# A change to a kernel

A Trainium2 kernel in raw Bass. Each change is traced through the code before it is run; then its result is given, and at the end why.

## The inputs

From the reference program:

~~~python
kernel_name = 'mk_prb_d4_jaxref_r8_4963f0'
~~~

The reference program's inputs, by name, type and shape:

~~~text
L0_attn_hidden_states: float32 [2, 2048, 128]
L0_attn_in_proj_w: float32 [128, 512]
L0_attn_conv_w: float32 [256, 4]
L0_attn_conv_b: float32 [256]
L0_attn_x_proj_w: float32 [256, 96]
L0_attn_dt_proj_w: float32 [64, 256]
L0_attn_dt_proj_b: float32 [256]
L0_attn_dt_ln_w: float32 [64]
L0_attn_b_ln_w: float32 [16]
L0_attn_c_ln_w: float32 [16]
L0_attn_A_log: float32 [256, 16]
L0_attn_D_skip: float32 [256]
L0_attn_out_proj_w: float32 [256, 128]
L0_attn_input_ln_w: float32 [128]
L0_attn_pre_moe_ln_w: float32 [128]
L0_attn_gate_w: float32 [128, 512]
L0_attn_up_w: float32 [128, 512]
L0_attn_down_w: float32 [512, 128]
L0_ffn_gate_w: float32 [32, 128]
L0_ffn_expert_gate: float32 [32, 64, 128]
L0_ffn_expert_up: float32 [32, 64, 128]
L0_ffn_expert_down: float32 [32, 128, 64]
L0_ffn_shared_gate_w: float32 [64, 128]
L0_ffn_shared_up_w: float32 [64, 128]
L0_ffn_shared_down_w: float32 [128, 64]
L1_attn_attention_mask: int32 [4, 512]
L1_attn_Wk: float32 [128, 128]
L1_attn_bk: float32 [128]
L1_attn_Wka: float32 [128, 128]
L1_attn_bka: float32 [128]
L1_attn_Wv: float32 [128, 128]
L1_attn_bv: float32 [128]
L1_attn_gamma: float32 [128]
L1_attn_beta: float32 [128]
L1_ffn_router_w: float32 [128, 4]
L1_ffn_router_b: float32 [4]
L1_ffn_load_balancer: float32 [4]
L1_ffn_sw_w1: float32 [128, 512]
L1_ffn_sw_w3: float32 [128, 512]
L1_ffn_sw_w2: float32 [512, 128]
L1_ffn_me_eq_w: float32 [128, 128]
L1_ffn_me_eq_b: float32 [128]
L1_ffn_me_wv: float32 [128, 128]
L1_ffn_me_bv: float32 [128]
L1_ffn_me_wo: float32 [128, 128]
L1_ffn_me_bo: float32 [128]
L1_ffn_me_c1w: float32 [128, 256]
L1_ffn_me_c1b: float32 [256]
L1_ffn_me_c2w: float32 [256, 128]
L1_ffn_me_c2b: float32 [128]
L1_ffn_ce_syn_w: float32 [128, 128]
L1_ffn_ce_syn_b: float32 [128]
L1_ffn_ce_wv: float32 [128, 128]
L1_ffn_ce_bv: float32 [128]
L1_ffn_ce_wo: float32 [128, 128]
L1_ffn_ce_bo: float32 [128]
L1_ffn_ce_n1g: float32 [128]
L1_ffn_ce_n1b: float32 [128]
L1_ffn_ce_f1w: float32 [128, 256]
L1_ffn_ce_f1b: float32 [256]
L1_ffn_ce_f2w: float32 [256, 128]
L1_ffn_ce_f2b: float32 [128]
L1_ffn_ce_n2g: float32 [128]
L1_ffn_ce_n2b: float32 [128]
L1_ffn_ce_gen_w: float32 [128, 128]
L1_ffn_ce_gen_b: float32 [128]
L1_ffn_ml_w1: float32 [128, 512]
L1_ffn_ml_b1: float32 [512]
L1_ffn_ml_w2: float32 [512, 128]
L1_ffn_ml_b2: float32 [128]
L2_attn_qkv_w: float32 [384, 128]
L2_attn_proj_w: float32 [128, 128]
L2_attn_proj_b: float32 [128]
L2_attn_curvature: float32 [1, 4, 1, 1]
L2_ffn_weight: float32 [128, 128]
L3_attn_Wq: float32 [128, 128]
L3_attn_bq: float32 [128]
L3_attn_Wk: float32 [128, 128]
L3_attn_bk: float32 [128]
L3_attn_Wv: float32 [128, 128]
L3_attn_bv: float32 [128]
L3_attn_Wo: float32 [128, 128]
L3_attn_bo: float32 [128]
L3_ffn_Wq: float32 [128, 512]
L3_ffn_Wkv: float32 [128, 1024]
L3_ffn_Ws: float32 [128, 8]
L3_ffn_Wo: float32 [8, 64, 128]
L3_ffn_bo: float32 [8, 128]
~~~

## The kernel

This version passes the check below. Parts that the changes do not touch are left out, as marked.

~~~python
from contextlib import ExitStack, contextmanager
import numpy as np
import concourse.bass as bass
from concourse import mybir
F32 = mybir.dt.float32
BF16 = mybir.dt.bfloat16
ALU = mybir.AluOpType
ACT = mybir.ActivationFunctionType
AX = mybir.AxisListType
B, S, D = 2, 2048, 128
T = B * S
CH = 512
NC = T // CH
CPB = S // CH
NT = T // 128
# ... lines 16 to 19 left out
        self.at, n = {}, 0
# ... lines 21 to 72 left out
    def ps(self, name, shape, dt=F32):
        return self.stack.enter_context(self.nc.psum_tensor(f"{self.name}_{name}", shape, dt))
    def sem(self, name):
        self.sems.append(self.nc.alloc_semaphore(f"{self.name}_{name}"))
        return self.sems[-1]
def wait(eng, sem, value, alone=None):
    eng.wait_ge(sem, value)
    if alone is not None:
        eng.sem_inc(alone, 1)
class Steps:
    def __init__(self, eng, sem):
        self.eng, self.sem, self.base, self.k = eng, sem, 0, 0
# ... lines 85 to 111 left out
        ps = sc.ps("ps", [128, NC * CH])
# ... lines 113 to 155 left out
def linear(nc, name, jobs):
    with Scope(nc, name) as sc:
        ps = sc.ps("ps", [128, NC * CH])
        ready, act_done, dve_done = sc.sem("ready"), sc.sem("act_done"), sc.sem("dve_done")
        counts = {"act": 0, "dve": 0}
        before = []
# ... lines 162 to 167 left out
        def place(job, b, k):
# ... lines 169 to 213 left out
def expert_blocks(nc, name, src, blocks, weights, dst, resid, bias=None):
# ... lines 215 to 217 left out
    with Scope(nc, name) as sc:
# ... lines 219 to 224 left out
        with nc.Block() as block:
            @block.tensor
            def _(pe):
# ... lines 228 to 233 left out
                with pe.Fori(0, NC) as c:
                    for j, blk in enumerate(blocks):
# ... lines 236 to 238 left out
                        if blk.get("up") is not None:
                            last = pe.matmul(u_ps[0:m[j], j % 2, :], blk["up"], cols(src, c), start=True, stop=True)
                        if blk.get("sel") is not None:
                            last = pe.matmul(w_ps[0:m[j], j % 2, :], blk["sel"], cols(weights, c), start=True, stop=True)
# ... lines 243 to 340 left out
def selective_scan(nc, dt, xs, zs, bc, bc_sel, A, D_skip, ident):
    NSEG = S // SEG
    with Scope(nc, "scan") as sc:
# ... lines 344 to 354 left out
        alone, pool_waits = sc.sem("dve_waits"), sc.sem("pool_waits")
# ... lines 356 to 506 left out
def router_logits(pe, ps, src, w, n, biases=None, ones=None):
    for t in range(NT):
        out = ps[:, t * n:(t + 1) * n]
        last = not biases
        mm = pe.matmul(out, src[:, t * 128:(t + 1) * 128], w, start=True, stop=last)
# ... lines 512 to 528 left out
        ps = sc.ps("ps", [128, T], BF16)
# ... lines 530 to 551 left out
def route_groups(nc, src, router, tri, w):
    groups, kept, k = 8, 4, 8
    with Scope(nc, "route0") as sc:
        score, work = sc.sb("score", [128, NT, NE0]), sc.sb("work", [128, NT, NE0])
# ... lines 556 to 558 left out
        ps = sc.ps("ps", [128, NT * NE0])
        own, logits_ready, scored = sc.sem("dve_step"), sc.sem("logits_ready"), sc.sem("scored")
# ... lines 561 to 623 left out
def route_softmax(nc, src, router, biases, ones_row, tri, w):
    with Scope(nc, "route1") as sc:
# ... lines 626 to 628 left out
        ps = sc.ps("ps", [128, NT * NE1])
        own, logits_ready, shifted, exped = sc.sem("dve_step"), sc.sem("logits_ready"), sc.sem("shifted"), sc.sem("exped")
# ... lines 631 to 698 left out
        ps = sc.ps("ps", [128, 8, CH])
# ... lines 700 to 721 left out
def four_experts(nc, x, xn, C, W, sel, ident_b):
    with Scope(nc, "l1f") as sc:
# ... lines 724 to 728 left out
        def part(name, j):
# ... lines 730 to 748 left out
def token_major(nc, name, src, w, n, dst):
    per = CH // n
    with Scope(nc, name) as sc:
        ps = sc.ps("ps", [128, NT * n])
        made, copied = sc.sem("made"), sc.sem("copied")
# ... lines 754 to 766 left out
def head_inputs(nc, xn, W, cos, sin, jobs):
# ... lines 768 to 771 left out
    with Scope(nc, "hi") as sc:
# ... lines 773 to 779 left out
        def part(tile, n, q):
            j, c = steps_of[n]
            return tile[:, j, q, c * CH:(c + 1) * CH]
        def slot(k, eng_steps):
# ... lines 784 to 786 left out
        with nc.Block() as block:
            @block.tensor
            def _(pe):
                def project(n):
                    j, c = steps_of[n]
                    if n >= 2:
                        pe.wait_ge(rotated, n - 1)
                    pe.matmul(a_ps[:, n % 2, :], jobs[j]["w"], cols(xn, c), start=True, stop=True)
                    pe.matmul(t_ps[:, n % 2, :], jobs[j]["ws"], cols(xn, c), start=True, stop=True).then_inc(projected, 1)
# ... lines 796 to 803 left out
            def _(act):
# ... lines 805 to 821 left out
                def mids(n):
                    act.wait_ge(rested, n + 1)
                    act.activation(part(parts, n, 1), rest[:, n % 4, :], ACT.Copy).then_inc(mid, 1)
                    act.wait_ge(t_rested, n + 1)
                    act.activation(part(t_parts, n, 1), t_rest[:, n % 4, :], ACT.Copy).then_inc(t_mid, 1)
# ... lines 827 to 829 left out
            def _(dve):
# ... lines 831 to 853 left out
                def rests(n):
# ... lines 855 to 857 left out
                    dve.tensor_tensor(rest[:, n % 4, :], a[:, n % 4, :], part(parts, n, 0), ALU.subtract).then_inc(rested, 1)
                def lows(n):
                    dve.wait_ge(mid, n + 1)
                    dve.tensor_tensor(part(parts, n, 2), rest[:, n % 4, :], part(parts, n, 1), ALU.subtract).then_inc(low, 1)
# ... lines 862 to 864 left out
            def _(pool):
                def rests(n):
# ... lines 867 to 869 left out
                    pool.tensor_tensor(t_rest[:, n % 4, :], time[:, n % 4, :], part(t_parts, n, 0), ALU.subtract).then_inc(t_rested, 1)
                def lows(n):
                    pool.wait_ge(t_mid, n + 1)
                    pool.tensor_tensor(part(t_parts, n, 2), t_rest[:, n % 4, :], part(t_parts, n, 1), ALU.subtract).then_inc(t_low, 1)
# ... lines 874 to 890 left out
        ps = sc.ps("ps", [128, 3, 2, 128], BF16)
# ... lines 892 to 922 left out
def load_stacks(sp, q_dst, k_dst, qd, kd, head, b, sem, rows=HD, at=0):
# ... lines 924 to 928 left out
def row_extremes(nc, name, loads, rows, heads, m, op, mask, ident_b):
    with Scope(nc, name) as sc:
        q, k = sc.sb("q", [64 + rows, 2, S], BF16), sc.sb("k", [64 + rows, 2, S], BF16)
        mt = sc.sb("mt", [128, 2, ST])
        ps = sc.ps("ps", [128, 2, S])
        loaded = [sc.sem("loaded0"), sc.sem("loaded1")]
        scored, reduced, kept, alone = sc.sem("scored"), sc.sem("reduced"), sc.sem("kept"), sc.sem("dve_waits")
        n_dma = [0]
        pairs = heads // 2
        with nc.Block() as block:
            @block.sync
            def _(sp):
                with sp.Fori(0, B) as b:
                    with sp.Fori(0, pairs) as hp:
                        for p in range(2):
                            sp.wait_ge(scored, ((b * pairs + hp) * 2 + (p + 1 - 2)) * ST + 2 * ST)
# ... lines 945 to 947 left out
            def _(pe):
                pe.sem_inc(scored, 2 * ST)
                with pe.Fori(0, B * pairs) as hp:
                    for p in range(2):
                        pe.wait_ge(loaded[p], (hp + 1) * (16 * n_dma[0]))
                        for i in range(ST):
                            pe.wait_ge(reduced, (hp * 2 + p) * ST + (i + 1))
                            n = (i + 1) * 128
                            for o in range(0, n, CH):
                                w = min(CH, n - o)
                                diagonal = o + w == n
                                half = slice(64 * (o // CH % 2), 64 * (o // CH % 2) + rows)
# ... lines 960 to 963 left out
                            mm.then_inc(scored, 1)
            @block.vector
            def _(dve):
                dve.sem_inc(reduced, 2)
                with dve.Fori(0, B * pairs) as hp:
                    for p in range(2):
                        for i in range(ST):
                            dve.wait_ge(scored, (hp * 2 + p) * ST + (i + 1 + 2 * ST))
                            n = (i + 1) * 128
                            dve.tensor_reduce(mt[:, p, i:i + 1], ps[:, i % 2, 0:n], AX.X, op).then_inc(reduced, 1)
                        wait(dve, reduced, (hp * 2 + p) * ST + (ST + 2), alone)
                        dve.tensor_copy(m[:, bass.ds((hp * 2 + p) * ST, ST)], mt[:, p, :]).then_inc(kept, 1)
                        wait(dve, kept, hp * 2 + (p + 1), alone)
STEPS = [(qc, st, 128 * max(st - 4 * qc, 0)) for qc in range(CPB) for st in range(4 * qc + 4)]
def causal_pass(nc, name, loads, rows, pairs, head0, values, o_dram, z_dram, mask_b, ident_b, chain=None):
    nh = 2 * len(STEPS)
    SP_RING, P_RING = 3, 4
    with Scope(nc, name) as sc:
        q, k = sc.sb("q", [64 + rows, 2, S], BF16), sc.sb("k", [64 + rows, 2, S], BF16)
        vq = sc.sb("vq", [128, ST, 4, 32])
        P = sc.sb("P", [128, P_RING, 2, CH])
        o_sb = sc.sb("o_sb", [128, S])
        s_ps, o_ps = sc.ps("s_ps", [128, SP_RING, 2, CH]), sc.ps("o_ps", [128, CH])
        loaded, v_ready = sc.sem("loaded"), sc.sem("v_ready")
        scored, exped, summed = sc.sem("scored"), sc.sem("exped"), sc.sem("summed")
        o_copied, o_stored, pool_step = sc.sem("o_copied"), sc.sem("o_stored"), sc.sem("pool_step")
        alone, sp_waits = sc.sem("pool_waits"), sc.sem("sp_waits")
        n_dma = [0]
        ch = chain(sc, P, s_ps) if chain else None
        with nc.Block() as block:
            @block.sync
            def _(sp):
                with sp.Fori(0, pairs) as hp:
# ... lines 997 to 1003 left out
                    wait(sp, o_copied, hp * CPB + (CPB + 1), sp_waits)
# ... lines 1005 to 1011 left out
            def _(pool):
                pool.memset(vq[:, :, :, :], 1.0).then_inc(pool_step, 1)
                pool.wait_ge(pool_step, 1)
                with pool.Fori(0, pairs) as hp:
                    wait(pool, summed, (hp + 1) * nh, alone)
# ... lines 1017 to 1020 left out
            def _(pe):
                pe.sem_inc(summed, nh)
                def score(hp, n):
                    qc, st, lo = STEPS[n // 2]
                    slot = n % SP_RING
                    pe.wait_ge(ch["freed"] if ch else exped, hp * nh + (n + 1 if n >= SP_RING else SP_RING))
                    diagonal = st >= 4 * qc
                    for v in range(2):
                        at = slice(64 * v, 64 * v + rows)
                        mm = pe.matmul(s_ps[:, slot, v, lo:CH], k[at, n % 2, st * 128:(st + 1) * 128],
                                       q[at, n % 2, qc * CH + lo:(qc + 1) * CH], start=True, stop=not diagonal)
                    if diagonal:
                        for v in range(2):
                            mm = pe.matmul(s_ps[:, slot, v, lo:lo + 128], ident_b, mask_b, start=False, stop=True)
                    mm.then_inc(scored, 1)
                def weigh(hp, n):
                    qc, st, lo = STEPS[n // 2]
                    pe.wait_ge(exped, hp * nh + (n + 1 + SP_RING))
                    if st == 0:
                        pe.wait_ge(o_copied, hp * CPB + (qc + 1))
                    for v in range(2):
                        j = 2 * (n % 2) + v
                        mm = pe.matmul(o_ps[32 * j:32 * j + 32, lo:CH], vq[:, st, j, :], P[:, n % P_RING, v, lo:CH],
                                       start=(st == 0), stop=(st == 4 * qc + 3))
                    mm.then_inc(summed, 1)
# ... lines 1046 to 1059 left out
            def _(act):
# ... lines 1061 to 1063 left out
                act.sem_inc(exped, SP_RING)
                with act.Fori(0, pairs) as hp:
                    for n in range(nh):
                        lo = STEPS[n // 2][2]
                        act.wait_ge(scored, hp * nh + (n + 1))
                        act.wait_ge(summed, hp * nh + (n + 1 - P_RING + nh))
                        act.activation(P[:, n % P_RING, :, lo:CH], s_ps[:, n % SP_RING, :, lo:CH], ACT.Exp).then_inc(exped, 1)
            @block.vector
            def _(dve):
                dve.sem_inc(o_copied, 1)
                with dve.Fori(0, pairs) as hp:
                    def collect(qc):
                        dve.wait_ge(summed, hp * nh + (sum(2 * (4 * c + 4) for c in range(qc + 1)) + nh))
# ... lines 1077 to 1131 left out
def hyperbolic(nc, C, W, qd, kd, qtd, ktd, m_hyp, values, o_dram, z_dram, io, ident_b, masks):
# ... lines 1133 to 1137 left out
    with Scope(nc, "hyp") as sc:
# ... lines 1139 to 1155 left out
        def chain(sc2, P, s_ps):
# ... lines 1157 to 1161 left out
            clipped, rooted, added, logged, shifted = (sc2.sem(n) for n in ("clipped", "rooted", "added", "logged", "shifted"))
            cosh_done, scaled = sc2.sem("arccosh"), sc2.sem("scaled")
            own_a, exp_raw = sc2.sem("act_step"), sc2.sem("exp_raw")
            RING = 3
# ... lines 1166 to 1169 left out
            def pe_part(pe, hp, s_ps):
                for qc in range(CPB):
                    for half in range(2):
                        n = qc * 2 + half
                        if n == 0:
                            pe.wait_ge(freed, hp * (2 * len(STEPS)) + RING)
                        if n >= RING:
                            pe.wait_ge(m_done, hp * 8 + (n - RING + 1))
# ... lines 1178 to 1182 left out
            def dve_part(dve, hp, nh, scored, exped, collect):
                for n in range(8):
                    dve.wait_ge(spread, hp * 8 + (n + 1))
                    dve.tensor_copy(mb[:, n // 2, 2 * (n % 2):2 * (n % 2) + 2, :], s_ps[:, n % RING, :, :]).then_inc(m_done, 1)
                dve.wait_ge(m_done, hp * 8 + 8)
                def clip(n):
                    lo = STEPS[n // 2][2]
                    dve.wait_ge(scored, hp * nh + (n + 1))
                    dve.wait_ge(exp_raw, hp * nh + (n + 1))
                    dve.tensor_scalar(a[:, n % 4, :, lo:], s_ps[:, n % RING, :, lo:], least, None, ALU.max).then_inc(freed, 1)
                    dve.wait_ge(freed, hp * nh + (n + 1 + RING))
# ... lines 1194 to 1205 left out
                def shift(n):
                    qc, _, lo = STEPS[n // 2]
                    half = n % 2
                    dve.wait_ge(logged, hp * nh + (n + 1))
                    dve.tensor_tensor(u[:, n % 4, :, lo:], u[:, n % 4, :, lo:], mb[:, qc, 2 * half:2 * half + 2, lo:],
                                      ALU.subtract).then_inc(shifted, 1)
                def hide(n):
                    qc, st, lo = STEPS[n // 2]
                    dve.wait_ge(exp_raw, hp * nh + (n + 5))
                    if st >= 4 * qc:
                        keep = masks["seen"].unsqueeze(1).to_broadcast([128, 2, 128])
                        dve.tensor_tensor(P[:, n % 4, :, lo:lo + 128], P[:, n % 4, :, lo:lo + 128], keep, ALU.mult).then_inc(exped, 1)
                    else:
                        dve.sem_inc(exped, 1)
# ... lines 1220 to 1235 left out
            def act_part(act, pairs, nh, scored, exped, summed):
                act.sem_inc(exped, RING)
                act.sem_inc(freed, RING)
# ... lines 1239 to 1251 left out
                def score(hp, n):
                    lo = STEPS[n // 2][2]
                    at = u[:, n % 4, :, lo:]
                    act.wait_ge(scaled, hp * nh + (n + 1))
                    steps(act.activation(at, at, ACT.Ln))
                    act.activation(at, at, ACT.Exp, scale=-1.0).then_inc(logged, 1)
                def exps(hp, n):
                    lo = STEPS[n // 2][2]
                    act.wait_ge(shifted, hp * nh + (n + 1))
                    act.wait_ge(summed, hp * nh + (n + 1 - 4 + nh))
                    act.activation(P[:, n % 4, :, lo:], u[:, n % 4, :, lo:], ACT.Exp).then_inc(exp_raw, 1)
# ... lines 1263 to 1276 left out
def column_softmax_sums(nc, qd, kd, r_dram):
    NHD, G, RING, E_RING, LAG = B * 16, 8, 3, 12, 10
    HALF = S // 2
    rows = NP * HD
    FIRST, LOOP = 2, 6
    N_LOOP = (NHD - FIRST) // LOOP
    with Scope(nc, "cs") as sc:
        q, k = sc.sb("q", [128, 2, S], BF16), sc.sb("k", [128, 2, S], BF16)
        E = sc.sb("E", [128, E_RING, 2, HALF])
        neg, z = sc.sb("neg", [128, 2, G, 2]), sc.sb("z", [128, 2, G, 2])
# ... lines 1287 to 1289 left out
        s_ps, r_ps = sc.ps("s_ps", [128, RING, HALF]), sc.ps("r_ps", [128, 2, CH])
        loaded, r_stored = [sc.sem("loaded0"), sc.sem("loaded1")], [sc.sem("r_stored0"), sc.sem("r_stored1")]
        scored, maxed, exped = sc.sem("scored"), sc.sem("maxed"), sc.sem("exped")
        gap_ready, gap_exped, w_ready = sc.sem("gap_ready"), sc.sem("gap_exped"), sc.sem("w_ready")
        summed, r_copied, own, cleared = sc.sem("summed"), sc.sem("r_copied"), sc.sem("dve_step"), sc.sem("cleared")
        sp_waits, alone = sc.sem("sp_waits"), sc.sem("dve_waits")
        n_dma = 4 * NP
        class Segment:
# ... lines 1298 to 1305 left out
            def slot(self, t, ring, per_tile=1):
# ... lines 1307 to 1311 left out
        with nc.Block() as block:
            @block.sync
            def _(sp):
                def get(it, p):
                    head = it * 2 + p
                    for base in (0, 64):
                        for slot in range(NP):
                            at = slice(base + slot * HD, base + (slot + 1) * HD)
                            for dst, src, stack in ((q, qd, Q_STACK), (k, kd, K_STACK)):
                                sp.dma_start(dst[at, p, :], src[stack[slot], :, bass.ds(head, 1), :].rearrange("x e n -> x (e n)"))\
# ... lines 1322 to 1329 left out
                with sp.Fori(0, NHD // 2 - 1) as it:
                    for p in range(2):
                        wait(sp, scored, (it * 2 + (p + 1)) * (2 * ST), sp_waits)
# ... lines 1333 to 1339 left out
            def _(pe):
                def score(seg, t, h):
                    p, i, u = (t // ST) % 2, t % ST, 2 * t + h
                    if i == 0 and h == 0:
                        pe.wait_ge(loaded[p], seg.count(8 * n_dma, (t // ST // 2 + 1) * 16 * n_dma))
                    pe.wait_ge(exped, seg.count(2 * ST, u + 1))
                    for c in range(2):
                        half = slice(64 * c, 64 * c + 64)
                        at = slice((2 * h + c) * CH, (2 * h + c + 1) * CH)
                        mm = pe.matmul(s_ps[:, seg.slot(u, RING, 2), c * CH:(c + 1) * CH], k[half, p, i * 128:(i + 1) * 128],
                                       q[half, p, at], start=True, stop=True)
                    mm.then_inc(scored, 1)
                def add_up(seg, t):
# ... lines 1353 to 1356 left out
                    for a in range(4):
                        weight = w[:, g, t % G, a // 2:a // 2 + 1].to_broadcast([128, 32])
                        mm = pe.matmul(r_ps[32 * a:32 * a + 32, t // ST % 2, :], weight,
                                       E[:, seg.slot(t, E_RING), a // 2, (a % 2) * CH:(a % 2 + 1) * CH],
                                       start=(i == 0), stop=(i == ST - 1))
                    mm.then_inc(summed, 1)
                def emit(seg):
                    for t in seg.tiles():
                        score(seg, t, 0)
                        score(seg, t, 1)
# ... lines 1367 to 1369 left out
                last = Segment(N_LOOP - 1, LOOP)
                for t in range(LOOP * ST - LAG, LOOP * ST):
                    add_up(last, t)
            @block.scalar
            def _(act):
                def emit(seg):
                    for t in seg.tiles():
# ... lines 1377 to 1379 left out
                        for h in range(2):
                            u = 2 * t + h
                            act.wait_ge(maxed, seg.count(2 * ST, u + 1))
                            act.activation(E[:, seg.slot(t, E_RING), h, :], s_ps[:, seg.slot(u, RING, 2), :], ACT.Exp,
                                           bias=neg[:, g, j, h:h + 1], accum_out=z[:, g, j, h:h + 1]).then_inc(exped, 1)
# ... lines 1385 to 1389 left out
            def _(dve):
                dve.memset(q[:, :, :], 0.0).then_inc(cleared, 1)
                dve.memset(k[:, :, :], 0.0).then_inc(cleared, 1)
                dve.sem_inc(exped, RING)
# ... lines 1394 to 1397 left out
                def gaps(seg, t):
                    g = (t // G) % 2
                    steps(dve.tensor_reduce(low[:, :, 0], neg[:, g, :, :], AX.X, ALU.min))
                    if seg.it is not None or t >= G:
                        dve.wait_ge(w_ready, seg.count(ST // G, t // G))
                    dve.tensor_tensor(gap[:, :, :], low[:, :, :].to_broadcast([128, G, 2]), neg[:, g, :, :],
                                      ALU.subtract).then_inc(gap_ready, 1)
                def weights(seg, t):
                    g = (t // G) % 2
                    dve.wait_ge(gap_exped, seg.count(ST // G, t // G + 1))
                    steps(dve.tensor_tensor(z[:, g, :, :], z[:, g, :, :], gap[:, :, :], ALU.mult))
                    steps(dve.tensor_reduce(total[:, :, 0], z[:, g, :, :], AX.X, ALU.add))
                    steps(dve.reciprocal(total[:, :, :], total[:, :, :]))
                    if seg.it is not None or t >= 2 * G:
                        dve.wait_ge(summed, seg.count(ST, t // G * G - G))
                    dve.tensor_tensor(w[:, g, :, :], gap[:, :, :], total[:, :, :].to_broadcast([128, G, 2]),
                                      ALU.mult).then_inc(w_ready, 1)
# ... lines 1415 to 1419 left out
                def emit(seg):
                    groups = seg.n * (ST // G)
                    def done():
                        for t in seg.tiles():
                            for h in range(2):
                                u, j, g = 2 * t + h, t % G, (t // G) % 2
                                dve.wait_ge(scored, seg.count(2 * ST, u + 1))
                                dve.tensor_reduce(neg[:, g, j, h:h + 1], s_ps[:, seg.slot(u, RING, 2), :], AX.X, ALU.max,
                                                  negate=True).then_inc(maxed, 1)
                                if j == G - 1 and h == 1:
                                    wait(dve, maxed, seg.count(2 * ST, u + 1), alone)
                                    gaps(seg, t)
                                if j == 1 and h == 0 and (seg.it is not None or t >= G):
                                    weights(seg, t - G)
# ... lines 1434 to 1444 left out
                last = Segment(N_LOOP - 1, LOOP)
                weights(last, LOOP * ST - 1)
                collect(last, LOOP - 1)
def embed_attention(nc, x, xn, C, W, io):
    with Scope(nc, "l3a") as sc:
# ... lines 1450 to 1456 left out
        project_parts(nc, "l3p", xn, [
            (W["W" + n], 1.0, W["b" + n], [(q, g, dram[q, :, :, c, :]) for q in range(3) for c, g in enumerate(groups)])
# ... lines 1459 to 1463 left out
        load(nc, "load_r", [(r[c * HD:(c + 1) * HD, :].rearrange("x (e t) -> x e t", t=128),
                             spread[c].unsqueeze(0).to_broadcast([HD, NT, 128])) for c in range(16)])
        small(nc, "vr", [("dve", lambda e: e.tensor_tensor(a[:, :], a[:, :], r[:, :], ALU.mult))])
        linear(nc, "l3o", [dict(terms=[(W["Wo"], a)], dst=x, by="dve", bias=W["bo"], add=x)])
def route_top3(nc, src, router, tri, s):
    with Scope(nc, "route3") as sc:
        sel, rank = sc.sb("sel", [128, NT, NH3]), sc.sb("rank", [128, NT, NH3])
        gt, eq = (sc.sb(n, [128, NT, NH3, NH3]) for n in ("gt", "eq"))
        ps = sc.ps("ps", [128, NT * NH3])
        own, logits_ready, scored = sc.sem("dve_step"), sc.sem("logits_ready"), sc.sem("scored")
        with nc.Block() as block:
# ... lines 1475 to 1478 left out
            def _(act):
                act.wait_ge(logits_ready, 1)
                act.activation(s.rearrange("p t e -> p (t e)"), ps[:, :], ACT.Sigmoid).then_inc(scored, 1)
            @block.vector
            def _(dve):
                steps = Steps(dve, own)
                dve.wait_ge(scored, 1)
                top_mask(dve, steps, s, sel[:, :, :], TOP3, NH3, tri, gt[:, :, :, :], eq[:, :, :, :], rank[:, :, :])
                steps(dve.tensor_tensor(s, s, sel[:, :, :], ALU.mult))
def start_output(nc, x, s, bo, ident, acc):
    with Scope(nc, "start") as sc:
        sT = sc.sb("sT", [NH3, 2, 4, 128])
        s_ps, a_ps = sc.ps("s_ps", [128, 2, CH]), sc.ps("a_ps", [128, 2, 4, 128])
        turned, turned_sb, added, copied = sc.sem("turned"), sc.sem("turned_sb"), sc.sem("added"), sc.sem("copied")
        with nc.Block() as block:
            @block.tensor
            def _(pe):
                for q in range(NT // 4):
                    if q >= 2:
                        pe.wait_ge(turned_sb, q - 1)
                    for t in range(4):
                        mm = pe.transpose(s_ps[0:NH3, q % 2, t * 128:(t + 1) * 128], s[:, 4 * q + t, :], ident)
                    mm.then_inc(turned, 1)
                    pe.wait_ge(turned_sb, q + 1)
                    if q >= 2:
                        pe.wait_ge(copied, q - 1)
                    for t in range(4):
                        tile = 4 * q + t
                        pe.matmul(a_ps[:, q % 2, t, :], x[:, tile * 128:(tile + 1) * 128], ident, start=True, stop=False)
                        mm = pe.matmul(a_ps[:, q % 2, t, :], sT[:, q % 2, t, :], bo, start=False, stop=True)
                    mm.then_inc(added, 1)
            @block.vector
            def _(dve):
                for q in range(NT // 4):
                    dve.wait_ge(turned, q + 1)
                    if q >= 2:
                        dve.wait_ge(added, q - 1)
                    dve.tensor_copy(sT[:, q % 2, :, :].rearrange("p t n -> p (t n)"), s_ps[0:NH3, q % 2, :]).then_inc(turned_sb, 1)
# ... lines 1517 to 1523 stand in the diff
        v = sc.sb("v", [128, 2, ST, DH3])
        P = sc.sb("P", [128, RING, 2, CH])
        mx, neg = sc.sb("mx", [128, 2, 4, 2]), sc.sb("neg", [128, 2, 4])
        lift = sc.sb("lift", [128, 2, CH])
        ones_f = sc.sb("ones_f", [128, 2])
# ... lines 1529 to 1546 stand in the diff
                emit(it, False, False)
            emit(NH3 - 1, False, True)
        def before(it, quad):
            return (it, quad - 1) if quad else (it - 1, QUADS - 1)
        with nc.Block() as block:
            @block.sync
            def _(sp):
                def get(it, p):
                    at = bass.ds(it * DH3, DH3)
                    for c in range(2):
                        for dst, src in ((q, qd), (k, kd)):
                            sp.dma_start(dst[half(c), p, :], src[at, p * S:(p + 1) * S]).then_inc(loaded[p], 16)
                    sp.dma_start(v[:, p, :, :].rearrange("p t d -> p (t d)"),
                                 vd[bass.ds(it, 1), :, p * ST * DH3:(p + 1) * ST * DH3].rearrange("h p n -> (h p) n")).then_inc(loaded[p], 16)
                get(0, 0)
                get(0, 1)
                with sp.Fori(0, NH3 - 1) as it:
                    for p in range(2):
                        wait(sp, weighed, it * N + (p + 1) * (N // 2), sp_waits)
# ... lines 1566 to 1590 stand in the diff
                    pe.wait_ge(exped, it * N + (g + 1))
                    if u == 0 and not (isinstance(it, int) and it * QUADS + quad == 0):
                        pe.wait_ge(o_copied, it * QUADS + quad)
                    for c in range(2):
                        mm = pe.matmul(o_ps[half(c), :], v[:, p, 2 * u + c, :], P[:, g % RING, c, :], start=(u == 0), stop=(u == UNITS - 1))
                    mm.then_inc(weighed, 1)
                def spread_maxima(it, quad):
                    pe.wait_ge(neg_ready, it * QUADS + (quad + 1))
# ... lines 1599 to 1606 stand in the diff
                        pe.wait_ge(y_added, it * QUADS + quad)
                    else:
                        pe.wait_ge(lifted, it * QUADS + (quad + 2))
                    pe.wait_ge(zs_ready, it * QUADS + (quad + 1))
                    for t in range(4):
                        mm = pe.matmul(x_ps[:, 2 * t:2 * t + 2], zs[:, quad % 2, t * 128:(t + 1) * 128], ones_f[:, :], start=True, stop=True)
                    mm.then_inc(z_ready, 1)
                def project(it, quad):
                    pe.wait_ge(z_read, it * QUADS + (quad + 1))
                    pe.wait_ge(o_copied, it * QUADS + (quad + 1))
                    for t in range(4):
                        mm = pe.matmul(x_ps[:, t * 128:(t + 1) * 128], o_sb[:, quad % 2, t * 128:(t + 1) * 128],
                                       wo2[:, bass.ds(it * 128, 128)], start=True, stop=True)
                    mm.then_inc(y_ready, 1)
# ... lines 1621 to 1650 stand in the diff
                heads(pe, emit)
# ... lines 1652 to 1658 stand in the diff
                    act.activation(lift[:, quad % 2, :], x_ps[:, :], ACT.Copy).then_inc(lifted, 1)
                def copy_o(it, quad):
                    act.wait_ge(weighed, it * N + (quad + 1) * UNITS)
                    if not (isinstance(it, int) and it * QUADS + quad < 2):
                        act.wait_ge(y_ready, it * QUADS + (quad - 1))
                    act.activation(o_sb[:, quad % 2, :], o_ps[:, :], ACT.Copy).then_inc(o_copied, 1)
                def emit(it, first, last):
                    if first:
                        copy_lift(it, 0)
                    for g in range(N):
                        quad, u = g // UNITS, g % UNITS
# ... lines 1670 to 1676 stand in the diff
                heads(act, emit)
            @block.gpsimd
            def _(pool):
                def emit(it, first, last):
                    for g in range(N):
                        quad, u = g // UNITS, g % UNITS
                        if u == 0:
                            continue
                        pool.wait_ge(exped, it * N + (g + 1))
                        if u == 1:
                            if not (first and quad == 0):
                                wait(pool, zs_ready, it * QUADS + quad, pool_waits)
                            pool.tensor_tensor(psum[:, :, :], P[:, (g - 1) % RING, :, :], P[:, g % RING, :, :], ALU.add).then_inc(pooled, 2)
                        else:
                            wait(pool, pooled, it * N + g, pool_waits)
                            pool.tensor_tensor(psum[:, :, :], psum[:, :, :], P[:, g % RING, :, :], ALU.add).then_inc(pooled, 1)
                        if u == UNITS - 1:
                            if not (first and quad < 2):
                                pool.wait_ge(z_ready, it * QUADS + (quad - 1))
                            wait(pool, pooled, it * N + (g + 1), pool_waits)
                            pool.tensor_tensor(zs[:, quad % 2, :], psum[:, 0, :], psum[:, 1, :], ALU.add).then_inc(zs_ready, 1)
                heads(pool, emit)
            @block.vector
            def _(dve):
# ... lines 1701 to 1725 stand in the diff
                    wait(dve, z_read, it * QUADS + (quad + 1), alone)
                    p, first_tile = quad // CPB, (quad // CPB) * ST + (quad % CPB) * 4
                    steps(dve.tensor_tensor(w[:, quad % 2, :].unsqueeze(2), rz[:, :].unsqueeze(2),
                                            s[:, first_tile:first_tile + 4, bass.ds(it, 1)], ALU.mult))
                def add(it, quad):
                    dve.wait_ge(y_ready, it * QUADS + (quad + 1))
                    first_tile = (quad // CPB) * ST + (quad % CPB) * 4
                    for t in range(4):
                        tile = acc[:, first_tile + t, :]
# ... lines 1735 to 1762 stand in the diff
                def counted(it, first, last):
                    steps.base, steps.k = (0, 0) if first else (it * (PER_QUAD * QUADS) - 1, 0)
                    emit(it, first, last)
                heads(dve, counted)
def project_parts(nc, name, xn, jobs):
    n_stores = 16 * len(jobs[0][3])
    with Scope(nc, name) as sc:
        parts = sc.sb("parts", [128, 2, 3, T], BF16)
        rest = sc.sb("rest", [128, 4, CH])
        ps = sc.ps("ps", [128, 4, CH])
        made, high, rested, mid, low = (sc.sem(n) for n in ("made", "high", "rested", "mid", "low"))
        stored = [sc.sem("stored0"), sc.sem("stored1")]
        steps = [(j, c) for j in range(len(jobs)) for c in range(NC)]
        with nc.Block() as block:
            @block.tensor
            def _(pe):
                for n, (j, c) in enumerate(steps):
                    if n >= 4:
                        pe.wait_ge(rested, n - 3)
                    pe.matmul(ps[:, n % 4, :], jobs[j][0], cols(xn, c), start=True, stop=True).then_inc(made, 1)
            @block.scalar
            def _(act):
                def middle(n):
                    j, c = steps[n]
                    act.wait_ge(rested, n + 1)
                    act.activation(parts[:, j % 2, 1, c * CH:(c + 1) * CH], rest[:, n % 4, :], ACT.Copy).then_inc(mid, 1)
                for n, (j, c) in enumerate(steps):
                    if c == 0 and j >= 2:
                        act.wait_ge(stored[j % 2], n_stores * (j // 2))
                    act.wait_ge(made, n + 1)
# ... lines 1793 to 1799 left out
            def _(dve):
                def last(n):
# ... lines 1802 to 1805 left out
                for n, (j, c) in enumerate(steps):
# ... lines 1807 to 1813 left out
                    if n >= 2:
                        last(n - 2)
                last(len(steps) - 2)
                last(len(steps) - 1)
            @block.sync
            def _(sp):
                for j, (_, _, _, stores) in enumerate(jobs):
# ... lines 1821 to 1828 left out
def project_values(nc, xn, w, vd):
    G = 8
    with Scope(nc, "pv") as sc:
        V = sc.sb("V", [128, 2, NH3, G, DH3])
        ps = sc.ps("ps", [128, 4, CH])
        made, copied, stored = sc.sem("made"), sc.sem("copied"), [sc.sem("stored0"), sc.sem("stored1")]
        with nc.Block() as block:
            @block.tensor
            def _(pe):
                for t in range(NT):
                    if t >= 4:
                        pe.wait_ge(copied, t - 3)
                    pe.matmul(ps[:, t % 4, :], xn[:, t * 128:(t + 1) * 128], w, start=True, stop=True).then_inc(made, 1)
            @block.scalar
            def _(act):
                for t in range(NT):
# ... lines 1845 to 1847 left out
                    act.wait_ge(made, t + 1)
# ... lines 1849 to 1858 left out
def project_rows(nc, name, xn, jobs):
    steps = [(j, c) for j in range(len(jobs)) for c in range(NC)]
    with Scope(nc, name) as sc:
        out = sc.sb("out", [128, 2, T])
        ps = sc.ps("ps", [128, 4, CH])
        made, stored = sc.sem("made"), [sc.sem("stored0"), sc.sem("stored1")]
        copied = [sc.sem("act_copied"), sc.sem("dve_copied")]
        with nc.Block() as block:
            @block.tensor
            def _(pe):
                for n, (j, c) in enumerate(steps):
                    if n >= 4:
                        pe.wait_ge(copied[n % 2], n // 2 - 1)
                    pe.matmul(ps[:, n % 4, :], jobs[j][0], cols(xn, c), start=True, stop=True).then_inc(made, 1)
            def copies(eng, which, copy):
                for n, (j, c) in enumerate(steps):
                    if n % 2 == which:
                        if c // 2 == 0 and j >= 2:
                            eng.wait_ge(stored[j % 2], 16 * (j // 2))
                        eng.wait_ge(made, n + 1)
# ... lines 1879 to 1886 left out
            def _(sp):
                for j, (_, _, dram) in enumerate(jobs):
# ... lines 1889 to 1893 left out
def routed_attention(nc, x, xn, C, W, acc):
    with Scope(nc, "l3f") as sc:
# ... lines 1896 to 1903 left out
        start_output(nc, x, s, W["bo3"], C["ident"], acc)
        dense_attention(nc, qd, kd, vd.rearrange("h p t d -> h p (t d)"), s, W["wo2"], C["ident"], acc)
# ... lines 1906 to 2064 left out
~~~

## The check

Each version is built for the chip and then run in the instruction-level simulator with its race detector on. The run must end, and the outputs must be finite and agree with the reference within bounds. A version can fail by a data race, a semaphore race, a deadlock, NaN or inf, wrong values, a read of memory that it has not written, or a refusal by the build. The simulator fills memory that was never written with NaN and refuses most reads of bytes that still belong to an earlier tile.

## Change 1, to the kernel above

~~~diff
--- before.py
+++ after.py
@@ -1517,7 +1517,7 @@
                     dve.wait_ge(added, q + 1)
                     dve.tensor_copy(acc[:, 4 * q:4 * q + 4, :], a_ps[:, q % 2, :, :]).then_inc(copied, 1)
 def dense_attention(nc, qd, kd, vd, s, wo2, ident, acc):
-    QUADS, UNITS, AHEAD, NEXT, RING = 2 * CPB, 8, 12, 2, 8
+    QUADS, UNITS, AHEAD, NEXT, RING, SLOTS = 2 * CPB, 8, 12, 2, 8, 3
     N = QUADS * UNITS
     with Scope(nc, "da") as sc:
         q, k = sc.sb("q", [128, 2, S]), sc.sb("k", [128, 2, S])
@@ -1529,18 +1529,29 @@
         psum, zs = sc.sb("psum", [128, 2, CH]), sc.sb("zs", [128, 2, CH])
         rz, w = sc.sb("rz", [128, 4]), sc.sb("w", [128, 2, 4])
         o_sb = sc.sb("o_sb", [128, 2, CH])
-        m_ps, s_ps = sc.ps("m_ps", [128, 2, CH]), sc.ps("s_ps", [128, 2, 2, CH])
+        s_ps = sc.ps("s_ps", [128, SLOTS, 2, CH])
         o_ps, x_ps = sc.ps("o_ps", [128, CH]), sc.ps("x_ps", [128, CH])
         loaded, cleared = [sc.sem("loaded0"), sc.sem("loaded1")], sc.sem("cleared")
-        max_scored, max_reduced = sc.sem("max_scored"), sc.sem("max_reduced")
         neg_ready, spread, lifted = sc.sem("neg_ready"), sc.sem("spread"), sc.sem("lifted")
-        scored, shifted, exped, weighed, pooled = sc.sem("scored"), sc.sem("shifted"), sc.sem("exped"), sc.sem("weighed"), sc.sem("pooled")
+        scored, taken, exped, weighed, pooled = sc.sem("scored"), sc.sem("taken"), sc.sem("exped"), sc.sem("weighed"), sc.sem("pooled")
         zs_ready, z_ready, z_read = sc.sem("zs_ready"), sc.sem("z_ready"), sc.sem("z_read")
         o_copied, y_ready, y_added = sc.sem("o_copied"), sc.sem("y_ready"), sc.sem("y_added")
         own, alone, sp_waits, pool_waits = sc.sem("dve_step"), sc.sem("dve_waits"), sc.sem("sp_waits"), sc.sem("pool_waits")
         N_DMA = 5
         def half(c):
             return slice(64 * c, 64 * c + 64)
+        def units(last):
+            every = [[("max", g + AHEAD), ("exp", g + NEXT), ("exp", g + NEXT + 1), ("max", g + AHEAD + 1)] for g in range(0, N, 2)]
+            return [[u for u in step if u[1] < N or not last] for step in every]
+        START = [("max", g) for g in range(AHEAD)] + [("exp", g) for g in range(NEXT)]
+        PER = sum(len(step) for step in units(False))
+        PLACE = {u: n for n, u in enumerate(u for step in units(False) for u in step)}
+        def made_by(it, kind, g):
+            if (kind, g) in PLACE:
+                return it * PER + (len(START) + PLACE[kind, g] + 1)
+            if isinstance(it, int) and it == 0:
+                return START.index((kind, g)) + 1
+            return it * PER + (len(START) + PLACE[kind, g + N] - PER + 1)
         def heads(eng, emit):
             emit(0, True, False)
             with eng.Fori(1, NH3 - 1) as it:
@@ -1566,25 +1577,22 @@
                         get(it + 1, p)
             @block.tensor
             def _(pe):
-                def maxima(it, g):
-                    p, quad, i, h = g // (N // 2), g // UNITS, g % UNITS // 2, g % 2
-                    if g % (N // 2) == 0:
+                def scores(it, n, kind, g, slot):
+                    it, g = (it, g) if g < N else (it + 1, g - N)
+                    p, quad = g // (N // 2), g // UNITS
+                    if kind == "max" and g % (N // 2) == 0:
                         pe.wait_ge(loaded[p], (it + 1) * (16 * N_DMA))
-                    if not (isinstance(it, int) and it * N + g == 0):
-                        pe.wait_ge(max_reduced, it * N + g)
-                    tile = (quad % CPB) * 4 + i
+                    if not (isinstance(n, int) and n < SLOTS):
+                        pe.wait_ge(taken, n - (SLOTS - 1))
                     for c in range(2):
-                        mm = pe.matmul(m_ps[:, c, :], q[half(c), p, tile * 128:(tile + 1) * 128],
-                                       k[half(c), p, (2 * h + c) * CH:(2 * h + c + 1) * CH], start=True, stop=True)
-                    mm.then_inc(max_scored, 1)
-                def score(it, g):
-                    p, quad, u = g // (N // 2), g // UNITS, g % UNITS
-                    if not (isinstance(it, int) and it * N + g < 2):
-                        pe.wait_ge(shifted, it * N + (g - 1))
-                    for c in range(2):
-                        kt = 2 * u + c
-                        mm = pe.matmul(s_ps[:, g % 2, c, :], k[half(c), p, kt * 128:(kt + 1) * 128],
-                                       q[half(c), p, (quad % CPB) * CH:(quad % CPB + 1) * CH], start=True, stop=True)
+                        if kind == "max":
+                            tile, part = (quad % CPB) * 4 + g % UNITS // 2, 2 * (g % 2) + c
+                            mm = pe.matmul(s_ps[:, slot, c, :], q[half(c), p, tile * 128:(tile + 1) * 128],
+                                           k[half(c), p, part * CH:(part + 1) * CH], start=True, stop=True)
+                        else:
+                            kt = 2 * (g % UNITS) + c
+                            mm = pe.matmul(s_ps[:, slot, c, :], k[half(c), p, kt * 128:(kt + 1) * 128],
+                                           q[half(c), p, (quad % CPB) * CH:(quad % CPB + 1) * CH], start=True, stop=True)
                     mm.then_inc(scored, 1)
                 def weigh(it, g):
                     p, quad, u = g // (N // 2), g // UNITS, g % UNITS
@@ -1599,8 +1607,7 @@
                     if not (isinstance(it, int) and it * QUADS + quad < 2):
                         pe.wait_ge(y_added, it * QUADS + (quad - 1))
                     for t in range(4):
-                        mm = pe.matmul(x_ps[:, t * 128:(t + 1) * 128], neg[:, quad % 2, t:t + 1].to_broadcast([128, 128]), ident,
-                                       start=True, stop=True)
+                        mm = pe.transpose(x_ps[:, t * 128:(t + 1) * 128], neg[:, quad % 2, t:t + 1].to_broadcast([128, 128]), ident)
                     mm.then_inc(spread, 1)
                 def z_sums(it, quad, last=False):
                     if last:
@@ -1621,30 +1628,26 @@
                 def emit(it, first, last):
                     if first:
                         pe.wait_ge(cleared, 1)
-                        for g in range(AHEAD):
-                            maxima(it, g)
-                            if g == UNITS - 1:
+                        for n, (kind, g) in enumerate(START):
+                            if (kind, g) == ("exp", 0):
                                 spread_maxima(it, 0)
-                        for g in range(NEXT):
-                            score(it, g)
-                    for g in range(N):
+                            scores(it, n, kind, g, n % SLOTS)
+                    n = 0
+                    for g, step in zip(range(0, N, 2), units(last)):
                         quad, u = g // UNITS, g % UNITS
                         lag = not (first and quad == 0)
-                        if u == 5 and not (last and quad == QUADS - 1):
+                        for kind, unit in step:
+                            late = 1 if n < 2 else 0
+                            scores(it, it * PER + (len(START) + n + late), kind, unit, n % SLOTS)
+                            n += 1
+                        weigh(it, g)
+                        weigh(it, g + 1)
+                        if u == 0 and lag:
+                            z_sums(*before(it, quad))
+                        if u == 2 and lag:
+                            project(*before(it, quad))
+                        if u == 4 and not (last and quad == QUADS - 1):
                             spread_maxima(*((it, quad + 1) if quad + 1 < QUADS else (it + 1, 0)))
-                        if g + AHEAD < N:
-                            maxima(it, g + AHEAD)
-                        elif not last:
-                            maxima(it + 1, g + AHEAD - N)
-                        if g + NEXT < N:
-                            score(it, g + NEXT)
-                        elif not last:
-                            score(it + 1, g + NEXT - N)
-                        if u == 1 and lag:
-                            z_sums(*before(it, quad))
-                        if u == 3 and lag:
-                            project(*before(it, quad))
-                        weigh(it, g)
                     if last:
                         z_sums(it, QUADS - 1, True)
                         project(it, QUADS - 1)
@@ -1652,7 +1655,7 @@
             @block.scalar
             def _(act):
                 def exp(it, g):
-                    act.wait_ge(shifted, it * N + (g + 1))
+                    act.wait_ge(taken, made_by(it, "exp", g))
                     act.activation(P[:, g % RING, :, :], P[:, g % RING, :, :], ACT.Exp).then_inc(exped, 1)
                 def copy_lift(it, quad):
                     act.wait_ge(spread, it * QUADS + (quad + 1))
@@ -1670,7 +1673,7 @@
                         exp(it, g)
                         if u == 1 and not (first and quad == 0):
                             copy_o(*before(it, quad))
-                        if u == 6 and not (last and quad == QUADS - 1):
+                        if u == 7 and not (last and quad == QUADS - 1):
                             copy_lift(*((it, quad + 1) if quad + 1 < QUADS else (it + 1, 0)))
                     if last:
                         copy_o(it, QUADS - 1)
@@ -1701,25 +1704,25 @@
                 dve.memset(ones_f[:, :], 1.0).then_inc(cleared, 1)
                 steps = Steps(dve, own)
                 PER_QUAD = 1
-                def maxima(it, g):
-                    dve.wait_ge(max_scored, it * N + (g + 1))
-                    dve.tensor_reduce(mx[:, g // UNITS % 2, g % UNITS // 2, g % 2:g % 2 + 1], m_ps[:, :, :].rearrange("p c n -> p (c n)"), AX.X, ALU.max,
-                                      negate=True).then_inc(max_reduced, 1)
-                def join(it, quad):
-                    wait(dve, max_reduced, it * N + (quad + 1) * UNITS, alone)
+                def maxima(it, g, made, slot):
+                    dve.wait_ge(scored, made)
+                    dve.tensor_reduce(mx[:, g // UNITS % 2, g % UNITS // 2, g % 2:g % 2 + 1], s_ps[:, slot, :, :].rearrange("p c n -> p (c n)"),
+                                      AX.X, ALU.max, negate=True).then_inc(taken, 1)
+                def join(it, quad, made):
+                    wait(dve, taken, made, alone)
                     if not (isinstance(it, int) and it * QUADS + quad < 2):
                         dve.wait_ge(spread, it * QUADS + (quad - 1))
                     dve.tensor_reduce(neg[:, quad % 2, :], mx[:, quad % 2, :, :], AX.X, ALU.min).then_inc(neg_ready, 1)
-                def shift(it, g):
+                def shift(it, g, made, slot):
                     quad = g // UNITS
-                    dve.wait_ge(scored, it * N + (g + 1))
+                    dve.wait_ge(scored, made)
                     if g % UNITS == 0:
                         dve.wait_ge(lifted, it * QUADS + (quad + 1))
                     if not (isinstance(it, int) and it * N + g < RING):
                         dve.wait_ge(weighed, it * N + (g - RING + 1))
                         dve.wait_ge(pooled, it * N + (g - RING + 1))
-                    dve.tensor_tensor(P[:, g % RING, :, :], s_ps[:, g % 2, :, :], lift[:, quad % 2, :].unsqueeze(1).to_broadcast([128, 2, CH]),
-                                      ALU.add).then_inc(shifted, 1)
+                    dve.tensor_tensor(P[:, g % RING, :, :], s_ps[:, slot, :, :], lift[:, quad % 2, :].unsqueeze(1).to_broadcast([128, 2, CH]),
+                                      ALU.add).then_inc(taken, 1)
                 def weights(it, quad):
                     dve.wait_ge(z_ready, it * QUADS + (quad + 1))
                     dve.reciprocal(rz[:, :], x_ps[:, 0:8:2]).then_inc(z_read, 1)
@@ -1735,28 +1738,28 @@
                         ins = dve.scalar_tensor_tensor(out=tile, in0=x_ps[:, t * 128:(t + 1) * 128], scalar=w[:, quad % 2, t:t + 1], in1=tile,
                                                        op0=ALU.mult, op1=ALU.add)
                     ins.then_inc(y_added, 1)
+                def take(it, kind, g, made, slot):
+                    it, g = (it, g) if g < N else (it + 1, g - N)
+                    if kind == "max":
+                        maxima(it, g, made, slot)
+                        if g % UNITS == UNITS - 1:
+                            join(it, g // UNITS, made)
+                    else:
+                        shift(it, g, made, slot)
                 def emit(it, first, last):
                     if first:
-                        for g in range(AHEAD):
-                            maxima(it, g)
-                            if g == UNITS - 1:
-                                join(it, 0)
-                        for g in range(NEXT):
-                            shift(it, g)
-                    for g in range(N):
+                        for n, (kind, g) in enumerate(START):
+                            take(it, kind, g, n + 1, n % SLOTS)
+                    n = 0
+                    for g, step in zip(range(0, N, 2), units(last)):
                         quad, u = g // UNITS, g % UNITS
-                        at, m = (it, g + AHEAD) if g + AHEAD < N else (it + 1, g + AHEAD - N)
-                        if not last or g + AHEAD < N:
-                            maxima(at, m)
-                            if m % UNITS == UNITS - 1:
-                                join(at, m // UNITS)
-                        if not last or g + NEXT < N:
-                            shift(*((it, g + NEXT) if g + NEXT < N else (it + 1, g + NEXT - N)))
-                        if not (first and quad == 0):
-                            if u == 2:
-                                weights(*before(it, quad))
-                            if u == 4:
-                                add(*before(it, quad))
+                        if u == 2 and not (first and quad == 0):
+                            weights(*before(it, quad))
+                        if u == 4 and not (first and quad == 0):
+                            add(*before(it, quad))
+                        for kind, unit in step:
+                            take(it, kind, unit, it * PER + (len(START) + n + 1), n % SLOTS)
+                            n += 1
                     if last:
                         weights(it, QUADS - 1)
                         add(it, QUADS - 1)
~~~

### Trace

1. The diff, in order.
- Constants: `SLOTS` = 3 is added. N = QUADS*UNITS = 8*8 = 64.
- PSUM: `m_ps` (2 banks) and `s_ps` (4 banks) become one `s_ps` of SLOTS*2 banks. `o_ps` and `x_ps` stay.
- Semaphores: `max_scored` and `max_reduced` go, and `shifted` is replaced by `taken`.
- New helpers: `units`, `START`, `PER`, `PLACE`, `made_by`.
- PE: `maxima` and `score` merge into `scores`. `spread_maxima` uses `pe.transpose`. `emit` walks pairs of g, and z_sums, project and spread move to u = 0, 2, 4.
- ACT: `exp` waits on `taken` at `made_by`. `copy_lift` moves from u 6 to u 7.
- DVE: `maxima` and `shift` take a count and a slot, `join` a count. `take` dispatches, and weights/add come before the takes of steps u = 2 and 4.

2. PSUM space. `s_ps` is 3*2 = 6 banks of 2 KiB, `o_ps` 1 and `x_ps` 1. That is 8 banks, exactly the 8 per partition. The old sum was also 2+4+1+1 = 8. It fits.

3. Slot rotation. START has 12 + 2 = 14 units, indices 0 to 13, slots n % 3. Indices 11, 12, 13 sit in slots 2, 0, 1. `emit` then sets `n = 0`, so index 14 takes slot 0, 15 slot 1, 16 slot 2. Does the restart overwrite a live slot?
- Index 14 with `late` = 1 passes 15 and waits `taken` >= 15-2 = 13, so index 12, the last in slot 0, is read.
- Index 15 passes 16 and waits 14, so index 13 in slot 1 is read.
- Index 16 waits 14 and needs index 11. Index 17 (slot 0) waits 15 and needs index 14.
- At a head's end, PER = 32*4 = 128 and positions 125, 126, 127 hold slots 2, 0, 1, the same pattern as START's end, so every later head starts alike.

The `late` term closes the restart.

4. DVE side. `take` gets `it * PER + (len(START) + n + 1)`; PE increments `scored` once per unit and DVE increments `taken` once per unit, both in the order of the same `units(last)` list. For it = 0, n = 0 the wait is `scored` >= 15, index 14. `join` waits `taken` at the same `made`, which covers the eight reductions. Counts agree.

5. `spread_maxima`. The transpose writes `in.T @ identity` into `x_ps`, and the input is `neg` broadcast to [128,128]. All data are fp32, as in `start_output`'s transpose. Element [k, m] of the output is neg[m], as the old matmul gave. In START it stands before ("exp", 0), after max 7 was scored, and `join(0, 0)` follows DVE's take of max 7. PE waits for `neg_ready` 1; DVE reaches it without later PE work.

6. Order inside a middle quad q (g = 8q + u).
- PE at u 0: z_sums(q-1) waits `lifted` for quad q, copied after exp(8q-1), and `zs_ready` from Pool, which needs exps up to 8q-1. Available.
- DVE at u 2: weights waits `z_ready` from PE's step u 0. PE at u 2 runs its four scores first. Its first scores need takes of step u 0, already before weights in DVE order. The third needs a take of step u 2, after weights, which needs only z_ready. Then project needs `z_read`. No cycle.
- DVE at u 4: add waits `y_ready` from PE's step u 2.
- PE at u 4: spread(q+1) needs `neg_ready` from max 8q+15, taken in step u 2 (g+13), and `y_added` from add at u 4.
- DVE at u 6 shifts 8q+8 and waits `lifted`. ACT gives it after exp(8q+7), which was shifted in step u 4. That does not depend on step u 6.

7. `x_ps` reuse: z_sums waits on the lift, weights read it, project waits `z_read`, spread waits `y_added`. Each write is behind the last reader. `w` and `rz` keep their order under `steps`, one step per quad.

8. SP reload: `weighed` >= it*64 + 32 covers the exp scores of half 0, each followed on PE by its weigh. The last maxima of half 0 (unit 31) were issued still earlier. No matmul in half 0 of the old head comes after. Matmuls complete in program order, so `weighed` covers them. Closed.

9. ACT's count, first and middle head. `PLACE` has exp keys 2 to 65. In step g the positions are 2g (max), 2g+1 (exp g+2), 2g+2 (exp g+3), 2g+3 (max).
- it = 0: exp 0 waits START.index + 1 = 13, exp 1 waits 14, exp 2 waits 14 + 1 + 1 = 16. Index 15 is exp 2, so count 16 is right.
- it >= 1: exp 0 uses PLACE[exp,64] = 125, so it*128 + 14 + 125 - 128 + 1 = it*128 + 12. DVE took it as (it-1)*128 + 14 + 125 + 1 = it*128 + 12. Equal.

10. ACT's count, last head. `heads` calls `emit(NH3 - 1, False, True)`, so PE and DVE walk `units(True)`, which drops units with number >= 64. `PLACE` was made from `units(False)` and `made_by` has no `last`. Do the two agree? Let base = (NH3-1)*128 + 14.
- Steps g = 0 to 50 are full, since g + 13 = 63 at g = 50: 26 steps, 104 units.
- g = 52: only exp 54 and 55, at real positions 104, 105. Then 56, 57 at 106, 107; 58, 59 at 108, 109; 60, 61 at 110, 111; 62, 63 at 112, 113. `taken` ends at base + 114.
- exp 63 waits PLACE = 2*60+2 = 122, so base + 123. The only increments of `taken` are `maxima` and `shift`; nothing raises it past base + 114. This wait can never pass.

11. Where it stops first.
- exp 54 waits base+106: shift of 55. Available.
- exp 55 waits base+107: shift of 56, scored in step 54 before weigh(54). Available.
- exp 56 (PLACE 109) waits base+110: shift of 59, scored in step 56 before weigh(56). It needs `weighed` of unit 51. Available.
- exp 57 (PLACE 110) waits base+111: shift of 60, real position 110. Its scores are issued in PE step 58, after PE's `weigh(it, 57)` in step 56, which waits `exped` >= it*64 + 58, that is, exp 57.

So ACT waits for DVE's shift 60, DVE waits for PE's scores 60, and PE waits for exp 57. The cycle is closed.

12. The extra waiting only delays ACT, so it makes no race before the stop. Nothing found in steps 2 to 9 fails earlier. The riskiest other place, the slot restart, is closed by `late`. The fault in steps 10 and 11 holds on every schedule, since it is arithmetic on a semaphore that never reaches the value. The forecast is a hang in the last head of `dense_attention`.

Verdict before the run: it deadlocks (chance of passing: 3 in 100).

### Result

The version deadlocked.

~~~text
DeadlockException: Deadlock detected!
simulate(): machine quiescent with 33 timeline(s) still parked — deadlock:
  core 0 I-22520: parked on SemWait { wait: SyncWait { sync_type: semaphore, id: 129, ant_name: Some("da_exped"), wait_mode: sem_ge_imm, wait_value: Some(504), wait_reg: None }, receive_overhead_ns: 29 }
  core 0 I-23257: parked on SemWait { wait: SyncWait { sync_type: semaphore, id: 128, ant_name: Some("da_taken"), wait_mode: sem_ge_imm, wait_value: Some(1017), wait_reg: None }, receive_overhead_ns: 8 }
[cut]
~~~

## Trying a fix

Step 10 found this fault. `da_exped` 504 = 7*64 + 56 is `weigh(7, 55)`; `da_taken` 1017 = 910 + 107 is `exp(7, 55)`. Position 106 is the shift of 56, which itself waits for the lift copied after that exp. `made_by` must use the last head's order.

~~~diff
--- before.py
+++ after.py
@@ -1548,6 +1548,7 @@
         PLACE = {u: n for n, u in enumerate(u for step in units(False) for u in step)}
         def made_by(it, kind, g):
-            if (kind, g) in PLACE:
-                return it * PER + (len(START) + PLACE[kind, g] + 1)
+            order = [u for step in units(isinstance(it, int) and it == NH3 - 1) for u in step]
+            if (kind, g) in order:
+                return it * PER + (len(START) + order.index((kind, g)) + 1)
             if isinstance(it, int) and it == 0:
                 return START.index((kind, g)) + 1
~~~

In head 7, exps 54 and 55 now wait for 1015 and 1016, and exp 63 for 1024, the final value of `taken`. Exp 55 no longer needs the shift of 56. Exps 0 and 1 still take their places from the previous full head, and the other heads keep their counts. No buffer or semaphore is added. The remaining risk is a fault in the final drain, or a wrong value, that the hang hid. Chance of passing: 91 in 100.

The patched version passed the check.

The pass confirms that the last head runs to its end with its own counts; it was not run on a chip. The patch cures the fault: each exp waits for its own shift, with no order added and nothing given up. "`da_exped` 504 ... is `weigh(7, 55)`" is firmer than the message: Pool's wait for unit 55 asks for the same value. PE and DVE already count along `units(last)`, so no other place needs mending.

## Why change 1 failed

A wait must not ask for more than the increments that can come ahead of it. The rule comes from the code. Before the change `shifted` rose once per exp unit, so `it * N + (g + 1)` held in every head; dropped maxima had a count of their own. The merged `taken` lost that protection. A chip would hang too: the cycle is plain semaphore arithmetic (not run on a chip).

The trace in hindsight. The trace's forecast of a hang in the last head was right. Step 10 decided it: its mismatch of `PLACE` with `units(True)` recounts correctly. Step 11 is false on the stopping place, in "exp 55 waits base+107 ... Available", so exp 56 and the cycle through exp 57 are never reached. Step 6 is false in "The third needs a take of step u 2": the third unit waits for the last take of the step before, and the fourth is the first to need a take of its own step. The last line of step 6, "That does not depend on step u 6", holds where `units(False)` is walked but not for quad 6 of the last head: there exp 55 waits for the shift of 56, which is taken in step u 6. The pass of the patched version supports the slot restart in step 3.

To carry over. When a semaphore now counts a merged list of units and some trip drops units, recompute each waiter's value from the list of the trip that makes the awaited increment, and for each wrong value in turn follow every wait of the instruction that would supply it.
